# A change to a kernel

A Trainium2 kernel in raw Bass. Each change is traced through the code before it is run; then its result is given, and at the end why.

## The reference

~~~python
import numpy as np
import jax
import jax.numpy as jnp
def _softmax(x, axis=-1):
    return jax.nn.softmax(x, axis=axis)
def _gelu(x):
    return jax.nn.gelu(x, approximate=True)
def _silu(x):
    return jax.nn.silu(x)
def _sigmoid(x):
    return jax.nn.sigmoid(x)
def _layernorm(x, axis=-1, eps=1e-05):
    m = jnp.mean(x, axis=axis, keepdims=True)
    v = jnp.var(x, axis=axis, keepdims=True)
    return (x - m) / jnp.sqrt(v + eps)
def _scatter_add(tgt, idx, src, axis=0):
    return tgt.at[idx].add(src)
def _segment_sum(src, seg, n):
    return jax.ops.segment_sum(src, seg, n)
kernel_name = 'mk_metaformer_d1_conv_nhwc768_r4_6bacf0'
def setup_inputs(seed: int=0):
    np.random.seed(seed)
    _w = jnp.asarray
    def _rec_inputs():
        import jax
        import jax.numpy as jnp
        _gk = jax.random.key(seed)
        x = -0.0005963 + 1.001 * jax.random.normal(jax.random.fold_in(_gk, 1), (4, 32, 32, 192), jnp.float32)
        return x
    x = _rec_inputs()
    def _L0_conv_setup():
        import jax, jax.numpy as jnp
        import numpy as np
        B, H, W, DIM, HEADS = (4, 32, 32, 192, 12)
        HD = DIM // HEADS
        key = jax.random.key(seed)
        ks = jax.random.split(key, 5)
        return {'x': jax.random.normal(ks[0], (B, H, W, DIM), jnp.float32), 'qkv_w': jax.random.normal(ks[1], (3 * DIM, DIM), jnp.float32) * 0.02, 'qkv_b': jnp.zeros((3 * DIM,), jnp.float32), 'proj_w': jax.random.normal(ks[2], (DIM, DIM), jnp.float32) * 0.02, 'proj_b': jnp.zeros((DIM,), jnp.float32), 'rel_pos_h': jax.random.normal(ks[3], (2 * H - 1, HD), jnp.float32) * 0.02, 'rel_pos_w': jax.random.normal(ks[4], (2 * W - 1, HD), jnp.float32) * 0.02}
    _L0_conv_all = _L0_conv_setup()
    _L0_conv_in = {k: v for k, v in _L0_conv_all.items() if k in ('qkv_w', 'qkv_b', 'proj_w', 'proj_b', 'rel_pos_h', 'rel_pos_w')}
    del _L0_conv_all
    def _L0_ffn_setup():
        import jax, jax.numpy as jnp
        import numpy as np
        NUM_EXPERT = 8
        TOP_K = 1
        key = jax.random.key(seed)
        ks = jax.random.split(key, 6)
        B, S, D, E, F = (8, 512, 192, 8, 469)
        scale = 0.02
        return {'x': jax.random.normal(ks[0], (B, S, D), dtype=jnp.float32), 'Wg': jax.random.normal(ks[1], (E, D), dtype=jnp.float32) * scale, 'bg': jnp.zeros((E,), dtype=jnp.float32), 'W1': jax.random.normal(ks[2], (E, F, D), dtype=jnp.float32) * scale, 'W2': jax.random.normal(ks[3], (E, F, D), dtype=jnp.float32) * scale, 'W3': jax.random.normal(ks[4], (E, D, F), dtype=jnp.float32) * scale}
    _L0_ffn_all = _L0_ffn_setup()
    _L0_ffn_in = {k: v for k, v in _L0_ffn_all.items() if k in ('Wg', 'bg', 'W1', 'W2', 'W3')}
    del _L0_ffn_all
    return {'x': x, 'L0_conv_qkv_w': _L0_conv_in['qkv_w'], 'L0_conv_qkv_b': _L0_conv_in['qkv_b'], 'L0_conv_proj_w': _L0_conv_in['proj_w'], 'L0_conv_proj_b': _L0_conv_in['proj_b'], 'L0_conv_rel_pos_h': _L0_conv_in['rel_pos_h'], 'L0_conv_rel_pos_w': _L0_conv_in['rel_pos_w'], 'L0_ffn_Wg': _L0_ffn_in['Wg'], 'L0_ffn_bg': _L0_ffn_in['bg'], 'L0_ffn_W1': _L0_ffn_in['W1'], 'L0_ffn_W2': _L0_ffn_in['W2'], 'L0_ffn_W3': _L0_ffn_in['W3']}
def reference(x, L0_conv_qkv_w, L0_conv_qkv_b, L0_conv_proj_w, L0_conv_proj_b, L0_conv_rel_pos_h, L0_conv_rel_pos_w, L0_ffn_Wg, L0_ffn_bg, L0_ffn_W1, L0_ffn_W2, L0_ffn_W3):
    import jax
    import jax.numpy as jnp
    def _L0_conv_ref(x, qkv_w, qkv_b, proj_w, proj_b, rel_pos_h, rel_pos_w):
        import jax, jax.numpy as jnp
        import numpy as np
        B, H, W, DIM, HEADS = (4, 32, 32, 192, 12)
        HD = DIM // HEADS
        b, h, w, dim = x.shape
        heads = HEADS
        hd = dim // heads
        n = h * w
        scale = hd ** (-0.5)
        xf = x.reshape(b, n, dim)
        qkv = xf @ qkv_w.T + qkv_b
        qkv = qkv.reshape(b, n, 3, heads, hd)
        qkv = jnp.transpose(qkv, (2, 0, 3, 1, 4)).reshape(3, b * heads, n, hd)
        q, k, v = (qkv[0], qkv[1], qkv[2])
        idx_h = jnp.arange(h)[:, None] - jnp.arange(h)[None, :] + (h - 1)
        idx_w = jnp.arange(w)[:, None] - jnp.arange(w)[None, :] + (w - 1)
        Rh = rel_pos_h[idx_h]
        Rw = rel_pos_w[idx_w]
        r_q = q.reshape(b * heads, h, w, hd)
        rel_h = jnp.einsum('bhwc,hkc->bhwk', r_q, Rh)
        rel_w = jnp.einsum('bhwc,wkc->bhwk', r_q, Rw)
        bias = (rel_h[:, :, :, :, None] + rel_w[:, :, :, None, :]).reshape(b * heads, n, n)
        attn = jax.nn.softmax(jnp.einsum('bnd,bmd->bnm', q * scale, k) + bias, axis=-1)
        out = jnp.einsum('bnm,bmd->bnd', attn, v)
        out = out.reshape(b, heads, n, hd).transpose(0, 2, 1, 3).reshape(b, n, dim)
        out = out @ proj_w.T + proj_b
        return out.reshape(b, h, w, dim)
    def _L0_ffn_ref(x, Wg, bg, W1, W2, W3):
        import jax, jax.numpy as jnp
        import numpy as np
        NUM_EXPERT = 8
        TOP_K = 1
        B, S, D = x.shape
        E = Wg.shape[0]
        xf = x.reshape(B * S, D)
        gate = xf @ Wg.T + bg
        vals, idx = jax.lax.top_k(gate, TOP_K)
        probs = jax.nn.softmax(vals, axis=-1)
        dispatch = jnp.sum(jax.nn.one_hot(idx, E, dtype=x.dtype) * probs[..., None], axis=1)
        h = jax.nn.silu(jnp.einsum('td,efd->tef', xf, W1)) * jnp.einsum('td,efd->tef', xf, W2)
        out = jnp.einsum('tef,edf,te->td', h, W3, dispatch)
        return out.reshape(B, S, D)
    def _gn(v, G=32, eps=1e-05):
        B_, H_, W_, C_ = v.shape
        g = v.reshape(B_, H_, W_, G, C_ // G)
        m = jnp.mean(g, axis=(1, 2, 4), keepdims=True)
        s = jnp.var(g, axis=(1, 2, 4), keepdims=True)
        return ((g - m) / jnp.sqrt(s + eps)).reshape(v.shape)
    def _ln_c(v, eps=1e-06):
        m = jnp.mean(v, axis=-1, keepdims=True)
        s = jnp.var(v, axis=-1, keepdims=True)
        return (v - m) / jnp.sqrt(s + eps)
    def _ln_t(v, eps=1e-05):
        m = jnp.mean(v, axis=-1, keepdims=True)
        s = jnp.var(v, axis=-1, keepdims=True)
        return (v - m) / jnp.sqrt(s + eps)
    def _to_tokens(v):
        B_, H_, W_, C_ = v.shape
        return v.reshape(B_, H_ * W_, C_)
    def _from_tokens(t, like):
        return t.reshape(like.shape)
    x = x + _L0_conv_ref(_ln_c(x), L0_conv_qkv_w, L0_conv_qkv_b, L0_conv_proj_w, L0_conv_proj_b, L0_conv_rel_pos_h, L0_conv_rel_pos_w)
    t = _to_tokens(x)
    t = t + _L0_ffn_ref(_ln_t(t), L0_ffn_Wg, L0_ffn_bg, L0_ffn_W1, L0_ffn_W2, L0_ffn_W3)
    x = _from_tokens(t, x)
    return x
_drawn_inputs = setup_inputs
def setup_inputs(seed=0):
    import zlib
    import numpy as np
    out = dict(_drawn_inputs(seed))
    spreads = {'L0_conv_qkv_b': (0.0, 0.326), 'L0_conv_proj_b': (0.0, 0.1), 'L0_ffn_bg': (0.0, 0.79)}
    factors = {'L0_conv_qkv_w': 8.0,
     'L0_conv_rel_pos_h': 8.0,
     'L0_conv_rel_pos_w': 8.0,
     'L0_ffn_Wg': 3.602,
     'L0_ffn_W1': 3.376,
     'L0_ffn_W2': 3.343,
     'L0_ffn_W3': 3.348}
    for name, (base, spread) in spreads.items():
        noise = np.random.default_rng([zlib.crc32(name.encode()), seed]).standard_normal(out[name].shape)
        drawn = base * np.exp(spread * noise) if base else spread * noise
        out[name] = jnp.asarray(drawn.astype(out[name].dtype))
    for name, factor in factors.items():
        out[name] = (out[name] * factor).astype(out[name].dtype)
    return out
~~~

## The kernel

This version passes the check below. Parts that the changes do not touch are left out, as marked.

~~~python
from contextlib import ExitStack
import concourse.bass as bass
from concourse import mybir
F32 = mybir.dt.float32
F16 = mybir.dt.float16
I32 = mybir.dt.int32
U32 = mybir.dt.uint32
ALU = mybir.AluOpType
ACT = mybir.ActivationFunctionType
AX = mybir.AxisListType.X
P = 128
B, H, W, D = 4, 32, 32, 192
HEADS, HD = 12, 16
N = H * W
T = B * N
TT = T // P
C = D // 2
BH = B * HEADS
HALF = 512
STEPS = T // HALF
TPS = HALF // P
# ... lines 22 to 28 left out
class Step:
    def __init__(self, n, group, slot, total, known):
        self.n, self.group, self.slot, self.total, self.known = n, group, slot, total, known
    def before(self, k):
        return not self.known or self.n >= k
    def after(self, k):
        return not self.known or self.n + k < self.total
def steps(engine, total, unroll, body):
    groups = total // unroll
    for j in range(unroll):
        body(Step(j, 0, j, total, True))
    if groups > 2:
        with engine.Fori(1, groups - 1) as g:
            for j in range(unroll):
                body(Step(unroll * g + j, g, j, total, False))
    for n in range(max(unroll, unroll * (groups - 1)), total):
        body(Step(n, n // unroll, n % unroll, total, True))
# ... lines 46 to 49 left out
def project(nc, g):
# ... lines 51 to 58 left out
    with ExitStack() as ctx:
        sb = lambda name, shape, dt=F32: ctx.enter_context(nc.sbuf_tensor(name, shape, dt))
        sem = lambda name: ctx.enter_context(nc.semaphore(name))
# ... lines 62 to 65 left out
        ones = sb("ones_rows", [P, HALF], F16)
# ... lines 67 to 70 left out
        xn = sb("xn", [P, 2, TPS, D])
        xt = [sb("xt_hi_top", [P, 2, HALF], F16), sb("xt_lo_top", [P, 2, HALF], F16), sb("xt_tail", [P, 2, HALF], F16)]
        k_hi, k_lo = sb("k_hi", [P, 2, 2, HALF], F16), sb("k_lo", [P, 2, 2, HALF], F16)
# ... lines 74 to 80 stand in the diff
        x_loaded = [sem(f"x_loaded{c}") for c in range(len(X_CHUNKS))]
        w_loaded, bias_loaded, ident_loaded, table_loaded = sem("w_loaded"), sem("bias_loaded"), sem("ident_loaded"), sem("table_loaded")
# ... lines 83 to 89 stand in the diff
        v_ready, v_copied = sem("v_ready"), sem("v_copied")
        q_stored = sem("q_stored")
        k_stored = [sem(f"k_stored{j}") for j in range(2)]
        rel_ready, rel_hi_done, rel_lo_done = sem("rel_ready"), sem("rel_hi_done"), sem("rel_lo_done")
        rel_stored = g.rel_stored
        def parts(m):
# ... lines 96 to 165 left out
        def _(pool):
# ... lines 167 to 184 left out
            nc.gpsimd.tensor_tensor(table_lo[:], table[:], table_hi[:], ALU.subtract).then_inc(table_chain, 1)
            pool.wait_ge(table_chain, 2)
            for h in range(GH):
                for dst, of in ((t_hi, table_hi), (t_lo, table_lo)):
                    nc.gpsimd.tensor_scalar(dst[:, :, :, h], of[:].rearrange("p (a s) -> p a s", a=2), head_mask[:, h:h + 1], None,
                                            ALU.mult).then_inc(blocks_ready, 1)
# ... lines 191 to 198 stand in the diff
        @block.vector
        def _(dve):
            def statistics(tiles):
                for t in tiles:
# ... lines 203 to 335 left out
            def transposes(n):
                j = n % 2
                if n == 0:
                    pe.wait_ge(xn_first, TPS)
                else:
                    pe.wait_ge(xn_next, TPS * n)
                    pe.wait_ge(xt_lo_ready, 2 * n)
                for i in range(TPS):
                    last = nc.tensor.transpose(ps[:, T_PS, i * P:(i + 1) * P], xn[:, j, i, 0:P], g.ident[:])
                last.then_inc(xt_ps_ready, 1)
                for i in range(TPS):
                    last = nc.tensor.transpose(ps[0:64, T_PS + 1, i * P:(i + 1) * P], xn[:, j, i, P:D], g.ident[:])
                last.then_inc(xt_ps_ready, 1)
# ... lines 349 to 406 left out
    for at, src in ((0, k_hi), (K_LO, k_lo), (LOWER, k_hi)):
# ... lines 408 to 410 left out
        for at, src in ((0, (q_hi, q_lo)[i]), (LOWER, (q_lo, q_hi)[i])):
            sp.dma_start(q[at:at + HD, 2 * i:2 * i + 2, :], copies(src, 2)).then_inc(inc, 16)
def load_positions(sp, g, head, slot):
    q, inc = g.q_side[slot], g.loaded[slot]
    for i in range(2):
        quarters = slice(2 * i, 2 * i + 2)
        for part in range(2):
            at = LOWER if part != i else 0
            rows, cols = (g.rel_split[axis, part, :, head, slot, :].rearrange("(a r) n -> r a n", a=2) for axis in range(2))
# ... lines 420 to 426 left out
def attention(nc, g):
    SLOTS = B
# ... lines 429 to 433 left out
    BANKS = 3
    MAX_AT, TURNED_AT, TURN = 8, 13, 2 * KT + 2
    HIGH = HD + 2 * HS
    with ExitStack() as ctx:
        sb = lambda name, shape, dt=F32: ctx.enter_context(nc.sbuf_tensor(name, shape, dt))
        sem = lambda name: ctx.enter_context(nc.semaphore(name))
        q_side, k_side, loaded, consts_loaded = g.q_side, g.k_side, g.loaded, g.att_consts_loaded
        values = [sb(f"values{j}", [P, KT, 2 * HD]) for j in range(SLOTS)]
        probs = sb("probs", [P, RING, HALF])
# ... lines 443 to 449 stand in the diff
        ring_ps = [ctx.enter_context(nc.psum_tensor(f"ring_ps{i}", [P, HALF], F32)) for i in range(BANKS)]
        out_ps = ctx.enter_context(nc.psum_tensor("out_ps", [P, QN], F32))
# ... lines 452 to 454 left out
        max_loaded = [sem(f"max_loaded{j}") for j in range(SLOTS)]
        values_ready = sem("values_ready")
        raw_ready, tile_max = sem("raw_ready"), sem("tile_max")
        max_repeated, max_t_ready, max_copied = sem("max_repeated"), sem("max_t_ready"), sem("max_copied")
# ... lines 459 to 464 stand in the diff
        def slot(s, ahead=0):
            return (s.slot + ahead) % SLOTS
        def head(s, ahead=0):
            return s.group + (s.slot + ahead) // SLOTS
        block = ctx.enter_context(nc.Block())
        @block.sync
        def _(sp):
# ... lines 472 to 478 left out
            def step(s):
                if s.after(3):
                    if s.before(1):
                        sp.wait_ge(scores_ready, 16 * s.n)
                    load_products(sp, g, head(s, 3), slot(s, 3))
                if s.after(1):
                    store_max(s.n + 1, slot(s, 1))
                if s.after(3):
                    load_positions(sp, g, head(s, 3), slot(s, 3))
            steps(sp, BH, SLOTS, step)
        @block.gpsimd
        def _(pool):
# ... lines 491 to 501 left out
            def step(s):
                if s.before(4):
                    pool.wait_ge(group_done, PAIR_TILES * (s.n - SLOTS + 1))
# ... lines 505 to 511 stand in the diff
            pe.wait_ge(ident_cast, 1)
            def raw_scores(n, j, t, reused):
                if reused:
                    pe.wait_ge(tile_max, KT * n + t - 1)
                for quarter in (0, 2, 1, 3):
                    at = quarter // 2 * LOWER
                    keys = slice(quarter * QN, (quarter + 1) * QN)
                    last = nc.tensor.matmul(max_ps[t % 2][:, keys], q_side[j][at:at + HIGH, quarter, t * P:(t + 1) * P],
                                            k_side[j][at:at + HIGH, keys], start=True, stop=True, skip_group_check=True, tile_position=(at, 0))
                last.then_inc(raw_ready, 1)
            def bank_free(s, at):
                at, back = at - BANKS, 0
                while True:
                    if at < 0:
                        at, back = at + TURN, 1
# ... lines 527 to 615 left out
            def step(s):
                for u in range(PAIR_TILES):
                    for i in range(GROUP):
                        k = GROUP * u + i
                        if i == 0 and (s.before(1) or u >= 2):
                            act.wait_ge(group_done, PAIR_TILES * s.n + u - 1)
                        act.wait_ge(scores_ready, 2 * KT * s.n + k + 1)
                        nc.scalar.activation(probs[:, u % 2 * GROUP + i, :], ring_ps[turn_of(k) % BANKS][:], ACT.Exp).then_inc(exp_done, 1)
                        if u == 0 and i == 3 and s.before(1):
                            copy_out(s.n - 1, s.before(2))
                        if k + 1 == MAX_AT and s.after(1):
                            copy_max(s.n + 1, slot(s, 1), head(s, -1) + 1 if s.before(1) else None)
# ... lines 628 to 630 left out
        def _(dve):
# ... lines 632 to 649 left out
            def step(s):
                for u in range(PAIR_TILES):
                    for i in range(2):
                        if u == 0 and s.after(1):
                            take_max(s.n + 1, slot(s, 1), 6 + i, False)
                        if u >= 1 and s.after(2):
                            take_max(s.n + 2, slot(s, 2), 2 * (u - 1) + i, u == 1 and i == 0)
                    if u == 2 and s.before(1):
                        normalize(s.n - 1, head(s, -1) + slot(s, -1) * HEADS, s.before(2))
            steps(dve, BH, SLOTS, step)
            normalize(BH - 1, HEADS - 1 + (B - 1) * HEADS, True)
FT = 128
EXPERTS, F = 8, 469
FC = 118
CHUNKS = [(c * FC, min(FC, F - c * FC)) for c in range(-(-F // FC))]
FFN_TILES = T // FT + EXPERTS - 1
# ... lines 666 to 672 stand in the diff
    with ExitStack() as ctx:
        sb = lambda name, shape, dt=F32: ctx.enter_context(nc.sbuf_tensor(name, shape, dt))
        sem = lambda name: ctx.enter_context(nc.semaphore(name))
        w = [sb("proj_w_top", [C, D]), sb("proj_w_bottom", [C + 1, D])]
        wg = [sb("gate_w_top", [C, EXPERTS]), sb("gate_w_bottom", [C + 1, EXPERTS])]
        att = sb("att", [P, 2, TPS, D])
        at = [sb("at_top", [C, 2, HALF]), sb("at_bottom", [C + 1, 2, HALF])]
        stats = sb("stats2", [P, TT, 6])
# ... lines 681 to 686 stand in the diff
        g_ps = [psum(f"gate_ps{i}", [P, TPS * EXPERTS]) for i in range(2)]
        tables_loaded, experts_loaded = sem("tables_loaded"), sem("experts_loaded")
        loaded, ones_set, att_ready = sem("gate_loaded"), sem("gate_ones"), sem("att_ready")
        at_ps_ready, at_ready, proj_ready, x1_ready = sem("at_ps_ready"), sem("at_ready"), sem("proj_ready"), sem("x1_ready")
# ... lines 691 to 696 stand in the diff
        def _(sp):
            sp.dma_start(w[0][:], g.proj_wt[0:C, :]).then_inc(loaded, 16)
            sp.dma_start(w[1][0:C, :], g.proj_wt[C:D, :]).then_inc(loaded, 16)
            sp.dma_start(w[1][C:C + 1, :], g.proj_b).then_inc(loaded, 16)
            sp.dma_start(wg[0][:], g.gate_wt[0:C, :]).then_inc(loaded, 16)
            sp.dma_start(wg[1][0:C, :], g.gate_wt[C:D, :]).then_inc(loaded, 16)
            sp.dma_start(wg[1][C:C + 1, :], g.gate_b).then_inc(loaded, 16)
            for name in ROUTE_TABLES:
                sp.dma_start(g.route_tables[name][:], g.route_dram[name]).then_inc(tables_loaded, 16)
            def store_residual(s):
                sp.wait_ge(x1_ready, 2 * s.n + 2)
                tiles = bass.ds(TPS * s.n, TPS)
# ... lines 709 to 729 stand in the diff
            pe.wait_ge(ones_set, 1)
            def transposes(src, slot, ready):
                for c in range(2):
                    for i in range(TPS):
                        last = nc.tensor.transpose(t_ps[c][:, i * P:(i + 1) * P], src[:, slot, i, c * C:(c + 1) * C], g.ident[:])
                    last.then_inc(ready, 1)
            pe.wait_ge(att_ready, 1)
            transposes(att, 0, at_ps_ready)
            def project_out(s):
# ... lines 739 to 744 left out
                for i in range(TPS):
                    for c in range(2):
                        last = nc.tensor.matmul(p_ps[2 * s.slot + i // 2][:, i % 2 * D:(i % 2 + 1) * D],
# ... lines 748 to 767 left out
        def _(act):
            def gather_heads(n, head_group, slot, reused):
                if reused:
                    act.wait_ge(at_ps_ready, 2 * n - 2)
                src = g.att_sb[:, bass.ds(head_group * HEADS, HEADS), slot * TPS:(slot + 1) * TPS, :]
# ... lines 773 to 775 left out
            def copy_at(s):
                if s.after(1):
                    gather_heads(s.n + 1, s.group + s.slot, 1 - s.slot, s.before(1))
                for c in range(2):
# ... lines 780 to 782 left out
                    nc.scalar.activation(at[c][0:C, s.slot, :], t_ps[c][:], ACT.Copy).then_inc(at_ready, 1)
# ... lines 784 to 786 left out
            def copy_gates(n, slot):
# ... lines 788 to 793 stand in the diff
                        act.wait_ge(gate_ready, s.n - 1)
                    else:
                        act.wait_ge(proj_ready, 2 * STEPS)
                    nc.scalar.activation(at[c][0:C, s.slot, :], t_ps[c][:], ACT.Copy).then_inc(tt_ready, 1)
# ... lines 798 to 802 left out
        def _(dve):
            def residual(s):
# ... lines 805 to 809 left out
                for i in range(TPS):
                    dve.wait_ge(x1_ready, 2 * s.n + i // 2 + 1)
                    t = TPS * s.n + i
                    nc.vector.bn_stats(stats[:, t, :], g.x_sb[:, t, :]).then_inc(stats_done, 1)
# ... lines 814 to 816 left out
            dve.wait_ge(shift_done, 1)
# ... lines 818 to 839 stand in the diff
    tt, stt = nc.vector.tensor_tensor, nc.vector.scalar_tensor_tensor
    tt(tmp, stats[:, :, 1], stats[:, :, 4], ALU.subtract).then_inc(chain, 1)
    tt(mean, stats[:, :, 1], stats[:, :, 4], ALU.add).then_inc(chain, 1)
    stt(var, stats[:, :, 2], eps * D, stats[:, :, 5], ALU.add, ALU.add).then_inc(chain, 1)
# ... lines 844 to 858 left out
ROUTE_TABLES = {"tri": [P, P], "ones": [P, P], "expert": [P, EXPERTS, TT], "run": [P, EXPERTS, TT], "fills": [P, EXPERTS, T // FT],
                "tile_no": [P, FFN_TILES, EXPERTS], "group_no": [P, TT, SG], "lane_no": [P, P], "tile": [P, TT], "lane_of": [P, 1]}
def route(nc, g):
    E = EXPERTS
    FULL = T // FT
    LT = 8
    with ExitStack() as ctx:
        sb = lambda name, shape, dt=F32: ctx.enter_context(nc.sbuf_tensor(name, shape, dt))
        sem = lambda name: ctx.enter_context(nc.semaphore(name))
        tri, ones, expert, run, fills, tile_no, group_no, lane_no, tile, lane_of = (g.route_tables[name] for name in ROUTE_TABLES)
        best, which, hot, cand = sb("best", [P, TT]), sb("which", [P, TT]), sb("hot", [P, E, TT], F16), sb("cand", [P, TT, E])
        total, upto, place = sb("total", [P, E, TT]), sb("upto", [P, E, TT]), sb("place", [P, E, TT])
        over, tiles, ends, before = sb("over", [P, E, FULL]), sb("tiles", [P, E]), sb("ends", [P, E]), sb("before_", [P, E])
        passed, experts_f, slot_f, slot = sb("passed", [P, FFN_TILES, E]), sb("experts_f", [P, FFN_TILES]), sb("slot_f", [P, TT]), sb("slot", [P, TT], I32)
        group_i, group, lane = sb("group_i", [P, TT], I32), sb("group", [P, TT]), sb("lane", [P, TT])
# ... lines 874 to 877 left out
        found_ps = ctx.enter_context(nc.psum_tensor("found_ps", [P, HALF], F32))
# ... lines 879 to 898 left out
        def _(dve):
# ... lines 900 to 935 left out
            for c in range(TT // LT):
                some = slice(c * LT, (c + 1) * LT)
# ... lines 938 to 948 left out
def experts(nc, g):
    with ExitStack() as ctx:
# ... lines 951 to 968 stand in the diff
        y_ready, y_added = sem("y_ready"), sem("y_added")
        turn, numbered, out_numbered = sem("turn"), sem("numbered"), sem("out_numbered")
        y_stored = [sem(f"y_stored{j}") for j in range(S)]
# ... lines 972 to 974 left out
        def _(pool):
# ... lines 976 to 984 left out
            def step(s):
                j = s.slot
                if s.after(S - 1):
                    fetch(s.n + S - 1, (j - 1) % S)
                if s.before(S):
                    pool.wait_ge(y_stored[j], 16 * s.group)
                    pool.sem_inc(turn, 1)
                nc.gpsimd.tensor_copy(out_numbers[:, j:j + 1], g.slot_token[:, bass.ds(s.n, 1)]).then_inc(out_numbered, 1)
                pool.wait_ge(out_numbered, s.n + 1)
                pool.wait_ge(y_added, s.n + 1)
                pool.sem_inc(turn, 1)
                pool.indirect_dma_start(g.out_rows, bass.IndirectOffsetOnAxis(ap=out_numbers[:, j:j + 1], axis=0),
                                        y[:, j, :], None, bounds_check=last_row, oob_is_err=False).then_inc(y_stored[j], 16)
            steps(pool, N_T, S, step)
            for j in range(S):
                pool.wait_ge(y_stored[j], 16 * ((N_T - j + S - 1) // S))
        @block.tensor
        def _(pe):
            def transposes(n, group, j, reused):
# ... lines 1004 to 1030 stand in the diff
            transposes(0, 0, 0, False)
# ... lines 1032 to 1046 stand in the diff
        def _(act):
# ... lines 1048 to 1074 stand in the diff
            def add_residual(n, j, stores):
                dve.wait_ge(y_ready, n + 1)
# ... lines 1077 to 1101 stand in the diff
    import numpy as np
# ... lines 1103 to 1108 left out
def constants():
    import numpy as np
    f = np.float32
    E = EXPERTS
# ... lines 1113 to 1128 left out
def build(nc, ins, out):
# ... lines 1130 to 1134 left out
    g.proj_wt, g.proj_b, g.gate_wt, g.gate_b = ins["proj_wt"], ins["proj_b"], ins["gate_wt"], ins["gate_b"]
    g.w1_t, g.w2_t, g.w3_t = ins["w1_t"], ins["w2_t"], ins["w3_t"]
    g.out_rows = out
    g.qk_split = nc.dram_tensor("qk_split", [2, 2, B * D, N], F16, kind="Internal").ap()
    g.rel_split = nc.dram_tensor("rel_split", [2, 2, H, HEADS, B, N], F16, kind="Internal").ap()
    g.token_rows = nc.dram_tensor("token_rows", [T, ROW], F32, kind="Internal").ap()
    g.token_tiles = g.token_rows.rearrange("(t p) d -> p t d", p=P)
    with ExitStack() as ctx:
        sb = lambda name, shape, dt=F32: ctx.enter_context(nc.sbuf_tensor(name, shape, dt))
        g.ident = sb("ident_sb", [P, P])
        g.x_sb = sb("x_sb", [P, TT, D])
        g.att_sb = sb("att_sb", [P, BH, KT, HD])
# ... lines 1147 to 1154 stand in the diff
            g.q_side = [sb(f"q_side{j}", [ROWS, 4, N], F16) for j in range(B)]
            g.k_side = [sb(f"k_side{j}", [ROWS, N], F16) for j in range(B)]
            g.loaded = [attention_ctx.enter_context(nc.semaphore(f"loaded{j}")) for j in range(B)]
            g.att_consts_loaded = attention_ctx.enter_context(nc.semaphore("att_consts_loaded"))
            g.rel_stored = [[attention_ctx.enter_context(nc.semaphore(f"rel_{part}_stored{j}")) for j in range(2)] for part in ("hi", "lo")]
# ... lines 1160 to 1166 stand in the diff
        experts(nc, g)
def kernel(x, L0_conv_qkv_w, L0_conv_qkv_b, L0_conv_proj_w, L0_conv_proj_b, L0_conv_rel_pos_h, L0_conv_rel_pos_w,
# ... lines 1169 to 1190 left out
~~~

## The check

Each version is built for the chip and then run in the instruction-level simulator with its race detector on. The run must end, and the outputs must be finite and agree with the reference within bounds. A version can fail by a data race, a semaphore race, a deadlock, NaN or inf, wrong values, a read of memory that it has not written, or a refusal by the build. The simulator fills memory that was never written with NaN and refuses most reads of bytes that still belong to an earlier tile. The race detector takes semaphore waits and drains, with what follows from them, as order. Queue order serves between TensorE's matmuls and transposes, except in the row-tile case below; on another engine it does not order a compute instruction's write after an earlier compute instruction's read, whatever the distance. It also counts as data races, when nothing orders them, two engines on one PSUM bank and 32-partition quadrant, reads included; two matmuls from different row tiles of one tiling mode into one bank and quadrant; and two Pool instructions in which different Q7 cores both read or both write the same 16 partitions, the cores being counted from each operand's start partition. A wait on an engine's compute instruction covers its earlier compute instructions. Most reads of SBUF or PSUM bytes last written under another tensor's name are refused, padding included.

## Change 1, to the kernel above

~~~diff
--- before.py
+++ after.py
@@ -74,7 +74,8 @@
         table, table_hi, table_lo = sb("table", [P, 2 * R]), sb("table_hi", [P, 2 * R], F16), sb("table_lo", [P, 2 * R])
         head_mask = sb("head_mask", [P, GH])
         t_hi, t_lo = sb("table_blocks_hi", [P, 2, R, GH], F16), sb("table_blocks_lo", [P, 2, R, GH], F16)
-        rel = [[sb(f"rel_{part}{j}", [P, B, N], F16) for j in range(2)] for part in ("hi", "lo")]
+        rel_tiles = g.weights[:, 0:2 * B * N].bitcast(F16).rearrange("p (t b n) -> p t b n", t=4, b=B)
+        rel = [[rel_tiles[:, 2 * part + j] for j in range(2)] for part in range(2)]
         stack = g.att_sb[:].rearrange("p n t d -> p (n t d)").bitcast(F16).rearrange("p (g n) -> p g n", g=GROUPS)
         ps = ctx.enter_context(nc.psum_tensor("project_ps", [P, 8, HALF], F32))
         T_PS, QK_PS, V_PS = 0, 2, 5
@@ -83,7 +84,7 @@
         stats_done, chain, root, root_done = sem("stats_done"), sem("att_chain"), sem("att_root"), sem("att_root_done")
         warm_set, shift_done, w_hi_done, w_split = sem("warm_set"), sem("shift_done"), sem("w_hi_done"), sem("w_split")
         bias_cleared, bias_hi_done, bias_split, v_sb_ones = sem("bias_cleared"), sem("bias_hi_done"), sem("bias_split"), sem("v_sb_ones")
-        ones_set, rows_zeroed = sem("ones_set"), sem("rows_zeroed")
+        ones_set = sem("ones_set")
         table_chain, blocks_ready = sem("table_chain"), sem("blocks_ready")
         xn_first, xn_next, xt_ps_ready, xt_hi_ready, xt_lo_ready = sem("xn_first"), sem("xn_next"), sem("xt_ps_ready"), sem("xt_hi_ready"), sem("xt_lo_ready")
         qk_ready, hi_done, lo_done = sem("qk_ready"), sem("hi_done"), sem("lo_done")
@@ -191,8 +192,6 @@
                 if 3 + h < STEPS:
                     normalize(3 + h)
             normalize(STEPS - 1)
-            nc.gpsimd.memset(g.slot_rows[:], 0.0).then_inc(rows_zeroed, 1)
-            pool.wait_ge(rows_zeroed, 1)
             for j in range(B):
                 pool.dma_start(g.k_side[j][HD:K_LO, :], g.key_rows_dram[0:2 * HS, :]).then_inc(g.att_consts_loaded, 16)
                 pool.dma_start(g.k_side[j][LOWER + HD:ROWS, :], g.key_rows_dram[2 * HS:, :]).then_inc(g.att_consts_loaded, 16)
@@ -443,7 +442,7 @@
         neg_max = sb("neg_max", [P, 2, KT], F16)
         max_copies = sb("max_copies", [P, 2, QUARTERS, KT], F16)
         max_rows = sb("max_rows", [QUARTERS * KT, 2, P], F16)
-        ident16 = sb("ident16", [P, P], F16)
+        ident16 = g.ident16
         out_t = sb("out_t", [P, QN])
         recip = sb("recip", [P, KT])
         max_ps = [ctx.enter_context(nc.psum_tensor(f"max_ps{i}", [P, N], F32)) for i in range(2)]
@@ -459,6 +458,7 @@
         scores_ready, exp_done, group_done = sem("scores_ready"), sem("exp_done"), sem("group_done")
         out_copied, turned = sem("out_copied"), sem("out_turned")
         recip_done, att_done, turn = sem("recip_done"), sem("att_done"), sem("max_turn")
+        tails_loaded, tops_loaded, split = sem("tails_loaded"), sem("tops_loaded"), sem("weights_split")
         def turn_of(k):
             at = k + (k >= MAX_AT)
             return at + (at >= TURNED_AT)
@@ -505,7 +505,43 @@
                 nc.gpsimd.tensor_copy(values[slot(s)][:, :, 0:VW], g.v_sb[:, head(s) + slot(s) * HEADS]).then_inc(values_ready, 1)
                 if s.after(1):
                     repeat_max(s.n + 1, slot(s, 1), s.before(1))
-            steps(pool, BH, SLOTS, step)
+            done = [0]
+            def split_step(instruction):
+                done[0] += 1
+                instruction.then_inc(split, 1)
+                pool.wait_ge(split, done[0])
+            def split_tail(c):
+                whole = g.weights[:, c * FP:c * FP + F]
+                split_step(nc.gpsimd.tensor_copy(g.w_tail[:, c, 0:F], whole))
+                split_step(nc.gpsimd.tensor_tensor(g.w_tail[TAIL:2 * TAIL, c, 0:F], whole[TAIL:2 * TAIL, :], g.w_tail[TAIL:2 * TAIL, c, 0:F], ALU.subtract))
+            def split_top(c):
+                whole = g.weights[:, (c + 1) * FP:(c + 1) * FP + F]
+                split_step(nc.gpsimd.tensor_copy(g.w_top[:, c, 0, 0:F], whole))
+                split_step(nc.gpsimd.tensor_tensor(g.w_top[:, c, 1, 0:F], whole, g.w_top[:, c, 0, 0:F], ALU.subtract))
+            by_channel = [w.rearrange("e k f -> k e f") for w in (g.w1_t, g.w2_t)]
+            TAILS_FROM, TOPS_FROM = 3, 24
+            for part in range(2):
+                for j in range(2):
+                    pool.wait_ge(g.rel_stored[part][j], 16 * (HEADS // 4))
+            staged = lambda first: g.weights[:, first * FP:(first + 2 * EXPERTS) * FP].rearrange("p (e h f) -> p h e f", h=2, f=FP)[:, :, :, 0:F]
+            for h in range(2):
+                for half in range(2):
+                    pool.dma_start(staged(0)[half * TAIL:(half + 1) * TAIL, h], by_channel[h][P:D]).then_inc(tails_loaded, 16)
+            for n in range(BH):
+                step(Step(n, n // SLOTS, n % SLOTS, BH, True))
+                if n == TAILS_FROM:
+                    pool.wait_ge(tails_loaded, 64)
+                if TAILS_FROM <= n < TAILS_FROM + 2 * EXPERTS:
+                    split_tail(n - TAILS_FROM)
+                if n == TAILS_FROM + 2 * EXPERTS:
+                    for h in range(2):
+                        pool.dma_start(staged(1)[:, h], by_channel[h][0:P]).then_inc(tops_loaded, 16)
+                if n == TOPS_FROM:
+                    pool.wait_ge(tops_loaded, 32)
+                if TOPS_FROM <= n < TOPS_FROM + 2 * EXPERTS:
+                    split_top(n - TOPS_FROM)
+            split_step(nc.gpsimd.memset(g.w_top[:, :, :, F:FP], 0.0))
+            split_step(nc.gpsimd.memset(g.w_tail[:, :, F:FP], 0.0))
         @block.tensor
         def _(pe):
             pe.wait_ge(consts_loaded, 16 * 2 * SLOTS)
@@ -666,7 +702,9 @@
 SLOTS_ALL = FFN_TILES * FT
 SG = SLOTS_ALL // P
 TAIL = D - P
-AT_TAIL, AT_X = D, D + TAIL
+FP = 472
+ROW_PART = 2 * P
+AT_X = ROW_PART
 ROW = AT_X + D
 S = 3
 def gate(nc, g):
@@ -681,6 +719,7 @@
         mean, shift = sb("mean2", [P, TT]), sb("shift2", [P, TT])
         var, rstd, tmp = sb("var2", [P, TT]), sb("rstd2", [P, TT]), sb("tmp2", [P, TT])
         tn = sb("tn", [P, 2, TPS, D])
+        parts = sb("tn_parts", [P, 2, TPS, 2, ROW_PART], F16)
         psum = lambda name, shape: ctx.enter_context(nc.psum_tensor(name, shape, F32))
         t_ps = [psum(f"at_ps{c}", [C, HALF]) for c in range(2)]
         p_ps = [psum(f"proj_ps{i}", [P, HALF]) for i in range(4)]
@@ -691,6 +730,7 @@
         stats_done, chain = sem("stats2_done"), sem("ffn_chain")
         root, root_done, shift_done, tn_ready = sem("root"), sem("root_done"), sem("shift2_done"), sem("tn_ready")
         x1_stored, tn_stored = [[sem(f"{what}_stored{j}") for j in range(2)] for what in ("x1", "tn")]
+        tn_hi_done, tn_lo_done, tails_doubled, rows_zeroed = sem("tn_hi_done"), sem("tn_lo_done"), sem("tails_doubled"), sem("rows_zeroed")
         tt_ps_ready, tt_ready, gate_ready, gate_copied = sem("tt_ps_ready"), sem("tt_ready"), sem("gate_ready"), sem("gate_copied")
         block = ctx.enter_context(nc.Block())
         @block.sync
@@ -709,21 +749,29 @@
                 sp.dma_start(g.token_tiles[:, tiles, AT_X:ROW], g.x_sb[:, tiles, :]).then_inc(x1_stored[s.slot], 16)
             steps(sp, STEPS, 2, store_residual)
             def store_normalized(s):
-                sp.wait_ge(tn_ready, TPS * s.n + TPS)
-                rows = g.token_tiles[:, bass.ds(TPS * s.n, TPS), :]
-                sp.dma_start(rows[:, :, 0:D], tn[:, s.slot]).then_inc(tn_stored[s.slot], 16)
-                sp.dma_start(rows[:, :, AT_TAIL:AT_X], tn[:, s.slot, :, P:D]).then_inc(tn_stored[s.slot], 16)
+                sp.wait_ge(tails_doubled, s.n + 1)
+                sp.dma_start(g.token_tiles[:, bass.ds(TPS * s.n, TPS), 0:AT_X],
+                             parts[:, s.slot].rearrange("p t q d -> p t (q d)").bitcast(F32)).then_inc(tn_stored[s.slot], 16)
             steps(sp, STEPS, 2, store_normalized)
             for j in range(2):
                 sp.wait_ge(x1_stored[j], 16 * (STEPS // 2))
-                sp.wait_ge(tn_stored[j], 32 * (STEPS // 2))
+                sp.wait_ge(tn_stored[j], 16 * (STEPS // 2))
             sp.wait_ge(tables_loaded, 16 * len(ROUTE_TABLES))
         @block.gpsimd
         def _(pool):
             nc.gpsimd.memset(at[1][C:C + 1, :, :], 1.0).then_inc(ones_set, 1)
             pool.wait_ge(ones_set, 1)
+            nc.gpsimd.memset(g.slot_rows[:], 0.0).then_inc(rows_zeroed, 1)
+            pool.wait_ge(rows_zeroed, 1)
             pool.wait_ge(loaded, 96)
             load_experts(pool, g, experts_loaded)
+            def double_tails(s):
+                pool.wait_ge(tn_hi_done, s.n + 1)
+                pool.wait_ge(tn_lo_done, s.n + 1)
+                nc.gpsimd.tensor_copy(parts[:, s.slot, :, :, D:ROW_PART], parts[:, s.slot, :, :, P:D]).then_inc(tails_doubled, 1)
+            for n in range(STEPS):
+                double_tails(Step(n, n // 2, n % 2, STEPS, True))
+            pool.wait_ge(experts_loaded, 16 * (EXPERTS + 1))
         @block.tensor
         def _(pe):
             pe.wait_ge(loaded, 96)
@@ -788,6 +836,10 @@
                 act.wait_ge(gate_ready, n + 1)
                 nc.scalar.activation(g.gates[:, bass.ds(TPS * n, TPS), :], g_ps[slot][:], ACT.Copy).then_inc(gate_copied, 1)
             def copy_tt(s):
+                act.wait_ge(tn_ready, TPS * s.n + TPS)
+                if s.before(2):
+                    act.wait_ge(tn_stored[s.slot], 16 * s.group)
+                nc.scalar.activation(parts[:, s.slot, :, 0, 0:D], tn[:, s.slot], ACT.Copy).then_inc(tn_hi_done, 1)
                 for c in range(2):
                     act.wait_ge(tt_ps_ready, 2 * s.n + c + 1)
                     if s.before(2):
@@ -818,22 +870,19 @@
             def normalize(s):
                 if s.before(2):
                     dve.wait_ge(tt_ps_ready, 2 * s.n - 2)
-                    dve.wait_ge(tn_stored[s.slot], 32 * s.group)
+                    dve.wait_ge(tn_stored[s.slot], 16 * s.group)
                 for i in range(TPS):
                     t = TPS * s.n + i
                     nc.vector.tensor_scalar(tn[:, s.slot, i, :], g.x_sb[:, t, :], rstd[:, bass.ds(t, 1)], shift[:, bass.ds(t, 1)],
                                             ALU.mult, ALU.add).then_inc(tn_ready, 1)
+                dve.wait_ge(tn_hi_done, s.n + 1)
+                nc.vector.tensor_tensor(parts[:, s.slot, :, 1, 0:D], tn[:, s.slot], parts[:, s.slot, :, 0, 0:D], ALU.subtract).then_inc(tn_lo_done, 1)
             steps(dve, STEPS, 2, normalize)
 def load_experts(pool, g, loaded):
     NC, full = len(CHUNKS), (len(CHUNKS) - 1) * FC
-    for h, src in enumerate((g.w1_t, g.w2_t)):
-        by_channel = src.rearrange("e k f -> k e f")
-        pool.dma_start(g.w_top[:, :, h, :], by_channel[0:P]).then_inc(loaded, 16)
-        pool.dma_start(g.w_tail[h * TAIL:(h + 1) * TAIL, :, :], by_channel[P:D]).then_inc(loaded, 16)
     for e in range(EXPERTS):
         pool.dma_start(g.w3[:, e, 0:NC - 1, :], g.w3_t[e, 0:full, :].rearrange("(c k) d -> k c d", k=FC)).then_inc(loaded, 16)
     pool.dma_start(g.w3[0:F - full, :, NC - 1, :], g.w3_t[:, full:F, :].rearrange("e k d -> k e d")).then_inc(loaded, 16)
-    pool.wait_ge(loaded, 16 * (4 + EXPERTS + 1))
 def inverse_root(nc, dve, stats, mean, var, rstd, shift, tmp, eps, chain, root, root_done, shift_done, tiles=slice(0, TT), calls=0):
     LINKS = 7
     stats, mean, var, rstd, shift, tmp = stats[:, tiles, :], mean[:, tiles], var[:, tiles], rstd[:, tiles], shift[:, tiles], tmp[:, tiles]
@@ -951,18 +1000,20 @@
         sb = lambda name, shape, dt=F32: ctx.enter_context(nc.sbuf_tensor(name, shape, dt))
         sem = lambda name: ctx.enter_context(nc.semaphore(name))
         NC = len(CHUNKS)
-        w_top, w_tail, w3 = sb("w_top", [P, S, 2, F]), sb("w_tail", [P, S, F]), sb("w3", [FC, S, NC, D])
+        w_top, w_tail = sb("w_top", [P, S, 2, 2, FP], F16), sb("w_tail", [P, S, 2, FP], F16)
+        w3 = sb("w3", [FC, S, NC, D])
         rows = g.slot_rows
+        parts_of = lambda j: rows[:, j, 0:AT_X].bitcast(F16)
         numbers, out_numbers = sb("numbers", [P, S], U32), sb("out_numbers", [P, S], U32)
-        tt = sb("slot_t", [P, S, 2 * FT])
-        act_sb = sb("silu", [FC, 2, FT])
+        tt = sb("slot_t", [P, S, 4, FT], F16)
+        act_sb = sb("silu", [FC, S, NC, FT])
         hid = sb("hidden", [FC, S, NC, FT])
         y = sb("y", [P, S, D])
-        psum = lambda name, shape: ctx.enter_context(nc.psum_tensor(name, shape, F32))
-        t_ps = psum("slot_ps", [P, 2 * FT])
-        h_ps = [[psum(f"hid{h}_ps{i}", [FC, HALF]) for h in range(2)] for i in range(3)]
+        psum = lambda name, shape, dt=F32: ctx.enter_context(nc.psum_tensor(name, shape, dt))
+        t_ps = psum("slot_ps", [P, 2 * HALF], F16)
+        h_ps = [[psum(f"hid{h}_ps{i}", [FC, HALF]) for h in range(2)] for i in range(S)]
         y_ps = psum("y_ps", [P, HALF])
-        top_taken, tail_taken = sem("top_taken"), sem("tail_taken")
+        top_taken, tail_taken, w3_taken = sem("top_taken"), sem("tail_taken"), sem("w3_taken")
         rows_loaded = [sem(f"rows_loaded{j}") for j in range(S)]
         t_ready, t_copied = sem("slot_t_ready"), sem("slot_t_copied")
         h_ready, silu_done, hid_done = sem("h_ready"), sem("silu_done"), sem("hid_done")
@@ -1004,27 +1055,25 @@
                 pe.wait_ge(rows_loaded[j], 16 * (group + 1))
                 if reused:
                     pe.wait_ge(t_copied, n)
-                for c in range(2):
-                    last = nc.tensor.transpose(t_ps[:, c * FT:(c + 1) * FT], rows[:, j, c * P:(c + 1) * P], g.ident[:])
+                for c in range(4):
+                    last = nc.tensor.transpose(t_ps[:, c * FT:(c + 1) * FT], parts_of(j)[:, c * P:(c + 1) * P], g.ident16[:])
                 last.then_inc(t_ready, 1)
-            def hidden(s, k):
-                j = s.slot
-                at, size = CHUNKS[k]
-                if s.before(1) or k >= 3:
-                    pe.wait_ge(hid_done, NC * s.n + k - 2)
-                out = h_ps[(j + k) % 3]
-                for h in range(2):
-                    nc.tensor.matmul(out[h][0:size, 0:FT], w_top[:, j, h, at:at + size], tt[:, j, 0:FT], start=True, stop=False)
-                for h in range(2):
-                    half = slice(h * TAIL, (h + 1) * TAIL)
-                    last = nc.tensor.matmul(out[h][0:size, 0:FT], w_tail[half, j, at:at + size], tt[half, j, FT:2 * FT],
-                                            start=False, stop=True, tile_position=(h * TAIL, 0))
+            def hidden(j, h):
+                hi_top, hi_tail, lo_top, lo_tail = (tt[:, j, c, :] for c in range(4))
+                for k in range(NC):
+                    some = slice(k * FC, (k + 1) * FC)
+                    out = h_ps[j][h][:, k * FT:(k + 1) * FT]
+                    nc.tensor.matmul(out, w_top[:, j, h, 0, some], hi_top, start=True, stop=False, skip_group_check=True)
+                    nc.tensor.matmul(out, w_top[:, j, h, 0, some], lo_top, start=False, stop=False, skip_group_check=True)
+                    nc.tensor.matmul(out, w_top[:, j, h, 1, some], hi_top, start=False, stop=False, skip_group_check=True)
+                    nc.tensor.matmul(out, w_tail[:, j, h, some], hi_tail, start=False, stop=False, skip_group_check=True)
+                    last = nc.tensor.matmul(out, w_tail[:, j, h, some], lo_tail, start=False, stop=True, skip_group_check=True)
                 last.then_inc(h_ready, 1)
             def output(n, j, reused):
+                pe.wait_ge(hid_done, n + 1)
+                pe.wait_ge(w3_taken, 2 * n + 2)
                 if reused:
                     pe.wait_ge(y_added, n)
-                for k, (at, size) in enumerate(CHUNKS):
-                    pe.wait_ge(hid_done, NC * n + k + 1)
                 for k, (at, size) in enumerate(CHUNKS):
                     last = nc.tensor.matmul(y_ps[:, 0:D], hid[0:size, j, k, :], w3[0:size, j, k, :], start=(k == 0), stop=(k == NC - 1))
                 last.then_inc(y_ready, 1)
@@ -1032,15 +1081,16 @@
             def step(s):
                 j = s.slot
                 pe.wait_ge(top_taken, s.n + 1)
-                pe.wait_ge(tail_taken, 3 * s.n + 3)
+                pe.wait_ge(tail_taken, s.n + 1)
                 pe.wait_ge(t_copied, s.n + 1)
-                hidden(s, 0)
+                if s.before(S):
+                    pe.wait_ge(hid_done, s.n - S + 1)
+                hidden(j, 0)
+                if s.after(1):
+                    transposes(s.n + 1, s.group + (j + 1) // S, (j + 1) % S, True)
+                hidden(j, 1)
                 if s.before(1):
                     output(s.n - 1, (j - 1) % S, s.before(2))
-                for k in range(1, NC):
-                    hidden(s, k)
-                    if k == 1 and s.after(1):
-                        transposes(s.n + 1, s.group + (j + 1) // S, (j + 1) % S, True)
             steps(pe, N_T, S, step)
             output(N_T - 1, (N_T - 1) % S, True)
         @block.scalar
@@ -1048,27 +1098,16 @@
             def copy_t(n, j, reused):
                 act.wait_ge(t_ready, n + 1)
                 if reused:
-                    act.wait_ge(h_ready, NC * (n - S + 1))
-                nc.scalar.activation(tt[:, j, :], t_ps[:], ACT.Copy).then_inc(t_copied, 1)
-            def take_top(n, j, reused):
-                e = act.value_load(g.tile_expert[0:1, bass.ds(n, 1)], min_val=0, max_val=EXPERTS - 1)
-                if reused:
-                    act.wait_ge(h_ready, NC * (n - S + 1))
-                nc.scalar.activation(w_top[:, j].rearrange("p h f -> p (h f)"), g.w_top[:, bass.ds(e, 1)].rearrange("p e h f -> p (e h f)"),
-                                     ACT.Copy).then_inc(top_taken, 1)
-            take_top(0, 0, False)
+                    act.wait_ge(h_ready, 2 * (n - S + 1))
+                nc.scalar.activation(tt[:, j].rearrange("p c t -> p (c t)"), t_ps[:, 0:4 * FT], ACT.Copy).then_inc(t_copied, 1)
             copy_t(0, 0, False)
-            take_top(1, 1, False)
             def step(s):
-                for k, (at, size) in enumerate(CHUNKS):
-                    act.wait_ge(h_ready, NC * s.n + k + 1)
-                    if s.before(1) or k >= 2:
-                        act.wait_ge(hid_done, NC * s.n + k - 1)
-                    nc.scalar.activation(act_sb[0:size, k % 2, :], h_ps[(s.slot + k) % 3][0][0:size, 0:FT], ACT.Silu).then_inc(silu_done, 1)
-                    if k == 1 and s.after(1):
-                        copy_t(s.n + 1, (s.slot + 1) % S, s.before(2))
-                if s.after(2):
-                    take_top(s.n + 2, (s.slot + 2) % S, s.before(1))
+                act.wait_ge(h_ready, 2 * s.n + 1)
+                if s.before(S):
+                    act.wait_ge(hid_done, s.n - S + 1)
+                nc.scalar.activation(act_sb[:, s.slot].rearrange("p k t -> p (k t)"), h_ps[s.slot][0][:], ACT.Silu).then_inc(silu_done, 1)
+                if s.after(1):
+                    copy_t(s.n + 1, (s.slot + 1) % S, s.before(2))
             steps(act, N_T, S, step)
         @block.vector
         def _(dve):
@@ -1077,25 +1116,36 @@
                 if stores is not None:
                     dve.wait_ge(y_stored[j], 16 * stores)
                 nc.vector.tensor_tensor(y[:, j], y_ps[:, 0:D], rows[:, j, AT_X:ROW], ALU.add).then_inc(y_added, 1)
-            def take_tail(n, j):
-                e = dve.value_load(g.tile_expert[0:1, bass.ds(n, 1)], min_val=0, max_val=EXPERTS - 1)
+            tops = g.w_top.rearrange("p (e h) q f -> p e (h q f)", h=2)
+            tails = g.w_tail.rearrange("p (e h) f -> p e (h f)", h=2)
+            def take_hidden(e, j):
+                nc.vector.tensor_copy(w_top[:, j:j + 1].rearrange("p s h q f -> p s (h q f)"), tops[:, bass.ds(e, 1), :]).then_inc(top_taken, 1)
+                nc.vector.tensor_copy(w_tail[:, j:j + 1].rearrange("p s h f -> p s (h f)"), tails[:, bass.ds(e, 1), :]).then_inc(tail_taken, 1)
+            def take_output(e, j):
                 left = F - (NC - 1) * FC
-                nc.vector.tensor_copy(w_tail[:, j:j + 1, :], g.w_tail[:, bass.ds(e, 1), :]).then_inc(tail_taken, 1)
-                nc.vector.tensor_copy(w3[:, j:j + 1, 0:NC - 1, :], g.w3[:, bass.ds(e, 1), 0:NC - 1, :]).then_inc(tail_taken, 1)
-                nc.vector.tensor_copy(w3[0:left, j:j + 1, NC - 1, :], g.w3[0:left, bass.ds(e, 1), NC - 1, :]).then_inc(tail_taken, 1)
-            take_tail(0, 0)
-            take_tail(1, 1)
+                nc.vector.tensor_copy(w3[:, j:j + 1, 0:NC - 1, :], g.w3[:, bass.ds(e, 1), 0:NC - 1, :]).then_inc(w3_taken, 1)
+                nc.vector.tensor_copy(w3[0:left, j:j + 1, NC - 1, :], g.w3[0:left, bass.ds(e, 1), NC - 1, :]).then_inc(w3_taken, 1)
+            expert_of = lambda n: dve.value_load(g.tile_expert[0:1, bass.ds(n, 1)], min_val=0, max_val=EXPERTS - 1)
+            for n in range(2):
+                e = expert_of(n)
+                take_hidden(e, n)
+                take_output(e, n)
             def step(s):
-                for k, (at, size) in enumerate(CHUNKS):
-                    dve.wait_ge(silu_done, NC * s.n + k + 1)
-                    if s.before(S):
-                        dve.wait_ge(y_ready, s.n - S + 1)
-                    nc.vector.tensor_tensor(hid[0:size, s.slot, k, :], h_ps[(s.slot + k) % 3][1][0:size, 0:FT], act_sb[0:size, k % 2, :], ALU.mult).then_inc(hid_done, 1)
-                    if k == 0 and s.before(1):
-                        back = (s.slot - 1) % S
-                        add_residual(s.n - 1, back, (s.group - (s.slot == 0)) if s.before(S + 1) else None)
+                two = (s.slot + 2) % S
                 if s.after(2):
-                    take_tail(s.n + 2, (s.slot + 2) % S)
+                    e = expert_of(s.n + 2)
+                    take_hidden(e, two)
+                dve.wait_ge(silu_done, s.n + 1)
+                dve.wait_ge(h_ready, 2 * s.n + 2)
+                if s.before(S):
+                    dve.wait_ge(y_ready, s.n - S + 1)
+                nc.vector.tensor_tensor(hid[:, s.slot].rearrange("p k t -> p (k t)"), h_ps[s.slot][1][:],
+                                        act_sb[:, s.slot].rearrange("p k t -> p (k t)"), ALU.mult).then_inc(hid_done, 1)
+                if s.before(1):
+                    back = (s.slot - 1) % S
+                    add_residual(s.n - 1, back, (s.group - (s.slot == 0)) if s.before(S + 1) else None)
+                if s.after(2):
+                    take_output(e, two)
             steps(dve, N_T, S, step)
             add_residual(N_T - 1, (N_T - 1) % S, (N_T - 1) // S)
 def key_rows():
@@ -1147,8 +1197,11 @@
         g.gates = sb("gates_sb", [P, TT, EXPERTS])
         g.tile_expert = sb("tile_expert", [P, FFN_TILES], I32)
         g.slot_token = sb("slot_token", [P, FFN_TILES], U32)
-        g.slot_rows = sb("slot_rows", [P, S, ROW])
-        g.route_tables = {name: sb(name + "_sb", shape, F16 if name in ("tri", "ones") else F32) for name, shape in ROUTE_TABLES.items()}
+        g.ident16 = sb("ident16", [P, P], F16)
+        TOPS = (2 * EXPERTS + 1) * FP
+        g.weights = sb("expert_weights", [P, TOPS + EXPERTS * FP])
+        g.w_top = g.weights[:, 0:2 * EXPERTS * FP].bitcast(F16).rearrange("p (c q f) -> p c q f", q=2, f=FP)
+        g.w_tail = g.weights[:, TOPS:].bitcast(F16).rearrange("p (c f) -> p c f", f=FP)
         with ExitStack() as attention_ctx:
             sb = lambda name, shape, dt=F32: attention_ctx.enter_context(nc.sbuf_tensor(name, shape, dt))
             g.v_sb = sb("v_sb", [P, BH, KT, VW])
@@ -1160,7 +1213,8 @@
             project(nc, g)
             attention(nc, g)
         sb = lambda name, shape, dt=F32: ctx.enter_context(nc.sbuf_tensor(name, shape, dt))
-        g.w_top, g.w_tail = sb("w_top_all", [P, EXPERTS, 2, F]), sb("w_tail_all", [P, EXPERTS, F])
+        g.slot_rows = sb("slot_rows", [P, S, ROW])
+        g.route_tables = {name: sb(name + "_sb", shape, F16 if name in ("tri", "ones") else F32) for name, shape in ROUTE_TABLES.items()}
         g.w3 = sb("w3_all", [FC, EXPERTS, len(CHUNKS), D])
         gate(nc, g)
         route(nc, g)
~~~

### Trace

1. Hunks in order.
- project: the four `rel_*` tiles become an F16 view of `g.weights` columns 0:8192; `rows_zeroed` and the `slot_rows` memset leave Pool.
- attention: `ident16` becomes `g.ident16`; new `tails_loaded`, `tops_loaded`, `split`; the Pool loop is unrolled over 48 heads and stages and splits W1/W2.
- constants: `FP`=472, `ROW_PART`=256, `AT_X`=256, `ROW`=448.
- gate: new `parts`, `tn_hi_done`, `tn_lo_done`, `tails_doubled`, `rows_zeroed`; one normalized store per step instead of two.
- `load_experts`: only w3, nine DMAs.
- experts: F16 `w_top`, `w_tail`, `tt`, `t_ps`; `h_ps` per slot; whole-tile SiLU and multiply; all expert copies on DVE; `w3_taken`.
- build: `g.weights` is [P, 11800]; `slot_rows` and the route tables are allocated after attention.

2. Space, project phase. Added: 11800*4 = 47200 plus `ident16` 256 = 47456 B. Removed: rel 4*8192 = 32768, `slot_rows` 3*448*4 = 5376, and tables 256+256+1024+1024+1024+1248+4992+512+128+4 = 10468, in all 48612 B. The phase shrinks. Attention has the outer tiles at about 98 KB, q/k sides 40960, `v_sb` about 26 KB, values 4096, probs about 16 KB and small tiles: near 188 KB of the roughly 208 KiB the Trainium skill's SBUF page gives. Experts come to about 183 KB. PSUM in experts: `t_ps` 1024 F16 = one bank, six `h_ps`, one `y_ps` = 8 banks.

3. Is the rel alias released before staging? Pool waits `g.rel_stored[part][j], 16 * (HEADS // 4)` = 48. The store lines are left out. The Pool loop does `normalize(3 + h)` for h in range(GH) and then `normalize(7)`, so GH is 4. Six [128, B, N] tiles per part over two j make three stores each, 48 with one DMA per tile. The count agrees with the shapes; the number of DMAs per tile cannot be read.

4. Weight staging. `staged(0)` covers columns 0:7552; `w_tail` starts at 8024. Four DMAs give `tails_loaded` 64, waited at n=3. `split_tail(c)` for n=3..18 reads c*472 and writes F16 chunk c above 8024. The copy puts hi in all 128 partitions, and the subtract replaces partitions 64:128 with lo. That operand starts at partition 64, so other Q7 cores serve those rows than in the copy. The two are separated by `pool.wait_ge(split, done[0])`, which the Trainium skill's GPSIMD page asks for between cores.

5. At n=19 the top DMAs write columns 472:8024, all tail reads having been waited; 8024 is exactly TOPS. `split_top(c)`, n=24..39, reads 472(c+1) and writes 472c..472(c+1). Does it destroy unread data? Chunk c's staged bytes belonged to top c-1, already read and waited. The last top reads 7552:8021 and writes 7080:7552. The pads 469:472 are zeroed afterwards, before experts. Every byte of `expert_weights` is written under one name.

6. Unrolled Pool loop: n//4 and n%4 give the same group and slot as `steps`. The added waits depend only on DMAs and on Pool itself, so they add no cycle.

7. Gate, step n. DVE writes tn (`tn_ready` 4n+4), ACT writes hi (`tn_hi_done`), and DVE waits n+1 and subtracts; its read of its own tn is ordered through ACT's wait. Pool waits both and doubles columns D:256. SP waits `tails_doubled` n+1 and stores 256 fp32 columns. At n=2, slot 0, DVE and ACT wait `tn_stored[0]` 16. Does that cover DVE's own earlier read of tn in the subtract? Store 0 follows `tails_doubled` 1, which follows `tn_lo_done` 1, so yes. PE's reads are covered by `tt_ps_ready` 2n-2. In a middle trip, n=4, the wait is 32, two stores. The final wait is 64 = 4 stores of one DMA each.

8. Could the gate deadlock? DVE step n waits for ACT's hi copy n, which needs tn n and ACT's earlier work. Lines 798 to 802 are left out; a `copy_gates(n-1)` there needs the gate matmuls of n-1 and at most the transposes of n, whose tn DVE writes before its new wait. The chain advances. Pool's w3 wait is moved behind its loop: 16*9 = 144, nine DMAs.

9. Reinterpretation. Token row: [hi 0:192, hi tail again, lo 0:192, lo tail again], 512 F16 = 256 fp32, with x at 256:448. A pair forms an fp32 NaN only if the upper F16 is itself NaN or inf, which these values do not reach. `slot_rows` is zeroed in gate after its allocation and waited, before any fetch.

10. Experts PE. The four transposes have F16 input, F16 identity and F16 PSUM output, with unit step and even runs, which the PSUM page of the Trainium skill describes as landing in place. Chunks 0..3 are hi_top, hi_tail, lo_top, lo_tail, as unpacked. Tail products: (w_hi, w_lo) by (x_hi, x_hi), then by (x_lo, x_lo), the full product. Top omits only lo*lo. Four groups share bank `h_ps[j][h]`; does `start=True` of k=1 harm k=0? Group k=0 is already complete and only bits are cleared. The columns reach 4*118 = 472, the padded width; the pads are zero.

11. Slots in experts. N_T = 39, S = 3.
- n=0: DVE takes tiles 0 and 1, then hidden weights of 2. PE waits `top_taken` 1 and `tail_taken` 1.
- n=5: DVE takes weights of 7 into slot 1, last read by hidden(4). `h_ready` 10 was waited in DVE step 4.
- `take_output(7)` overwrites w3 slot 1, read by output(4); `add_residual(4)` has waited `y_ready` 5.
- PE rewrites `h_ps[2]` after `hid_done` 3, tile 2. ACT's `act_sb[2]` has the same wait. `hid[2]` waits `y_ready` 3.
- `copy_t(6)` into tt slot 0 waits `h_ready` 8, above the 8 = 2*3+2 that ends tile 3.
- `transposes(6)` waits `t_copied` 6, so ACT has left the `t_ps` bank.
- n=38: `s.after(1)` and `s.after(2)` are false; output(38) waits `w3_taken` 78 = 2*39.

Correction to the tt item: 8 equals, rather than exceeds, the value needed; it is sufficient.

12. Bank conflicts: ACT reads `h_ps[j][0]` while PE writes `h_ps[j][1]`, another bank. DVE reads `[j][1]` after `h_ready` 2n+2. All these matmuls sit on row position 0.

13. Deadlock in experts: `transposes(n+1)` needs the rows fetched in Pool step n-1. Pool step n-2 ends on `y_added` n-1, met by DVE step n-1 after output(n-2) in PE step n-1. Output(n-1) needs `hid_done` n from DVE step n-1. No cycle. The fetch's own waits (left out) keep names whose per-tile meaning may matter; `y_added` is unchanged and `h_ready` is not.

14. Precision: two F16 parts keep about 22 bits of x. Weights near 0.07 have lo near 3e-5, which is subnormal but represented to about 6e-8. Routing still uses fp32 tn, and the hidden sums are fp32 in PSUM.

15. Weighing: no fault is met. The riskiest new access is Pool's staging DMA over the rel tiles, closed by `pool.wait_ge(g.rel_stored[part][j], 16 * (HEADS // 4))` as far as the shapes show; next is DVE's overwrite of `w_top`, closed by the previous step's `dve.wait_ge(h_ready, 2 * s.n + 2)`. The remaining doubt lies in the left-out stores and fetch. The forecast is a pass.

Verdict before the run: it passes the check (chance of passing: 83 in 100).

### Result

The version passed the check. It also gave the right result on a Trainium2 chip.

## Why change 1 passed

A near version produced NaN or inf:

~~~text
NonfiniteError: x_sb has 3062 nan elements, 1.5574137369791665%
~~~

From that version to this one (the hunks that bear on the fault; 2 others are left out):

~~~diff
--- before.py
+++ after.py
@@ -705,6 +705,6 @@
 FP = 472
 ROW_PART = 2 * P
-AT_X = 2 * ROW_PART
-ROW = AT_X + 2 * D
+AT_X = ROW_PART
+ROW = AT_X + D
 S = 3
 def gate(nc, g):
@@ -747,10 +747,10 @@
                 sp.wait_ge(x1_ready, 2 * s.n + 2)
                 tiles = bass.ds(TPS * s.n, TPS)
-                sp.dma_start(g.token_tiles[:, tiles, AT_X:ROW], g.x_sb[:, tiles, :].bitcast(F16)).then_inc(x1_stored[s.slot], 16)
+                sp.dma_start(g.token_tiles[:, tiles, AT_X:ROW], g.x_sb[:, tiles, :]).then_inc(x1_stored[s.slot], 16)
             steps(sp, STEPS, 2, store_residual)
             def store_normalized(s):
                 sp.wait_ge(tails_doubled, s.n + 1)
                 sp.dma_start(g.token_tiles[:, bass.ds(TPS * s.n, TPS), 0:AT_X],
-                             parts[:, s.slot].rearrange("p t q d -> p t (q d)")).then_inc(tn_stored[s.slot], 16)
+                             parts[:, s.slot].rearrange("p t q d -> p t (q d)").bitcast(F32)).then_inc(tn_stored[s.slot], 16)
             steps(sp, STEPS, 2, store_normalized)
             for j in range(2):
@@ -1004,4 +1004,5 @@
         w3 = sb("w3", [FC, S, NC, D])
         rows = g.slot_rows
+        parts_of = lambda j: rows[:, j, 0:AT_X].bitcast(F16)
         numbers, out_numbers = sb("numbers", [P, S], U32), sb("out_numbers", [P, S], U32)
         tt = sb("slot_t", [P, S, 4, FT], F16)
@@ -1187,5 +1188,5 @@
     g.qk_split = nc.dram_tensor("qk_split", [2, 2, B * D, N], F16, kind="Internal").ap()
     g.rel_split = nc.dram_tensor("rel_split", [2, 2, H, HEADS, B, N], F16, kind="Internal").ap()
-    g.token_rows = nc.dram_tensor("token_rows", [T, ROW], F16, kind="Internal").ap()
+    g.token_rows = nc.dram_tensor("token_rows", [T, ROW], F32, kind="Internal").ap()
     g.token_tiles = g.token_rows.rearrange("(t p) d -> p t d", p=P)
     with ExitStack() as ctx:
@@ -1213,5 +1214,5 @@
             attention(nc, g)
         sb = lambda name, shape, dt=F32: ctx.enter_context(nc.sbuf_tensor(name, shape, dt))
-        g.slot_rows = sb("slot_rows", [P, S, ROW], F16)
+        g.slot_rows = sb("slot_rows", [P, S, ROW])
         g.route_tables = {name: sb(name + "_sb", shape, F16 if name in ("tri", "ones") else F32) for name, shape in ROUTE_TABLES.items()}
         g.w3 = sb("w3_all", [FC, EXPERTS, len(CHUNKS), D])
~~~

The token row carries two kinds of data under one dtype: F16 split parts and fp32 x. The passing version types `g.token_rows` and `g.slot_rows` as F32, stores x with plain `g.x_sb[:, tiles, :]`, and views the parts through `.bitcast(F32)`. An F16 pair forms an fp32 NaN or inf only if its upper F16 has all five exponent bits set, so finite parts never do. PE views the fetched row as F16 again only for columns 0:256 (`parts_of`).

The near version did the reverse: the row was F16 and `store_residual` sent `g.x_sb[:, tiles, :].bitcast(F16)`. The low half of a finite fp32 is arbitrary mantissa bits. One store has 128*4*384 = 196608 F16 elements; 3062 of them is the printed 1.557%. Of the 98304 low halves about 1 in 32, some 3072, have an all-ones exponent. So the message names `x_sb`, though its fp32 values were likely finite.

The deciding rule comes from the message: the checker judges finiteness in the access's dtype. The store only copies bits, so harm on a chip is unlikely; the near version was not run there.

The aliases over `g.weights` hold too: top c writes 472c to 472(c+1), bytes already read as staged top c-1 (for c = 0, as staged tail 0).

The trace in hindsight. The forecast was right. Step 9 decided it: it tested whether a pair of F16 parts can read as an fp32 NaN and closed it on the upper half's exponent. It did not consider the opposite packing, which is the near version's fault. Step 11's "above the 8" was corrected within the trace to equality. Step 3 (rel stores, GH), step 8 (lines around the gate copies) and step 13 (the fetch's own waits) rested on left-out lines; the simulator pass settles these for the checker, and the chip run shows only a right result.

To carry over. When one buffer or DRAM row carries both F16 and fp32 data through a bitcast, check which dtype each access declares: finite F16 pairs are never NaN or inf as fp32, but the low halves of finite fp32 values can be NaN or inf as F16, and this checker reports them.
